# A change to a kernel

A Trainium2 kernel in raw Bass. Each change is traced through the code before it is run; then its result is given, and at the end why.

## The inputs

From the reference program:

~~~python
kernel_name = 'mk_lm_tower_d1_tok_ids256_r4_63e016'
~~~

The reference program's inputs, by name, type and shape:

~~~text
x: int32 [8, 512]
L0_tok_E0: float32 [25000, 75]
L0_tok_E1: float32 [25000, 75]
L0_tok_W0: float32 [75, 64]
L0_tok_b0: float32 [64]
L0_tok_W1: float32 [75, 64]
L0_tok_b1: float32 [64]
L0_tok_Wa: float32 [64, 1]
L0_tok_ba: float32 [1]
L0_attn_Q: float32 [8, 32, 64]
L0_attn_K: float32 [8, 32, 64]
L0_attn_VO: float32 [8, 64, 64]
L0_ffn_W1: float32 [64, 256]
L0_ffn_b1: float32 [256]
L0_ffn_Wg: float32 [256, 8]
L0_ffn_bg: float32 [8]
L0_ffn_Wd: float32 [8, 256, 64]
L0_ffn_bd: float32 [8, 64]
~~~

## The kernel

This version passes the check below. Parts that the changes do not touch are left out, as marked.

~~~python
from contextlib import ExitStack
import numpy as np
import concourse.bass as bass
from concourse import mybir
FP32 = mybir.dt.float32
FP32R = mybir.dt.float32r
INT32 = mybir.dt.int32
ALU = mybir.AluOpType
ACT = mybir.ActivationFunctionType
AX = mybir.AxisListType
B, T, C = 8, 512, 64
EMB = 75
H, R = 8, 32
HID, NE = 256, 8
P = 128
J = T // P
HG = P // R
G = H // HG
M = HID // P
NT = H * J
PAIRS = H // 2
PT = 2 * J
GR = 2 * PAIRS
QUAD = NT // GR
LEAD = 4
S_BANKS, ST_BANKS, SH_BANKS = 3, 2, 2
P_BUFS = 2 * QUAD
VOW = 2 * C + 2
EW = C + 1
EPS = 1e-5
EXP_LN = "natural_log_exp_and_others"
QO, KO, FO, WCOLS = 0, 256, 512, 768
FIRST, LAST = -17, GR * B + 15
BEFORE = (
    ("y1", 16), ("x_t", -8), ("vo30", 9), ("vo31", 9), ("e0_t", -14), ("e1_t", -14), ("vo00", 3), ("vo01", 3),
    ("x2_t", 12), ("row3", 4), ("vo10", 5), ("vo11", 5), ("row0", -2), ("vo20", 7), ("vo21", 7))
BEHIND = (
    ("row1", 0), ("q0", -8), ("k0", -8), ("y2", 17), ("row2", 2), ("y3", 18), ("p0", -13), ("p1", -13),
    ("q1", -4), ("k1", -4), ("hid0", 13), ("hid1", 13), ("gate", 14), ("y0", 15))
OTHERS = {
    "gather": -16, "logits": -12, "alpha": -11, "blend": -11, "moments0": -10, "power0": -10, "normal0": -9, "xa": -9,
    "moments1": 10, "power1": 10, "normal1": 11, "route": 15, "out": 20}
OTHERS.update({f"stack{h}": h - 6 for h in range(H)})
OTHERS.update({f"{name}{p}": 2 * p + at for name, at in (("parts", -2), ("shift", -2), ("ctx", 2), ("acc", 3)) for p in range(PAIRS)})
OTHERS.update({f"mix{j}": 16 + j for j in range(J)})
WHEN = {**dict(BEFORE + BEHIND), **OTHERS}
MOVED = {}
def due(s, name):
    return [b for b in range(B) if GR * b + WHEN[name] + MOVED.get((name, b), 0) == s]
def claims(s, table):
    return [(name, b) for name, _ in table for b in due(s, name)]
CLAIMS = [use for s in range(FIRST, LAST) for table in (BEFORE, BEHIND) for use in claims(s, table)]
PLACE = {use: n for n, use in enumerate(CLAIMS)}
LINKS = {"alpha": 3, "ln1": 4, "ln2": 4, "gate": 7}
def lm_tower(nc, tokens, emb, emb_WB, wa_row, ba_col, weights, vo, vo_last, fb1, Wg, bg_bd, WdT, out):
    ctx = ExitStack()
    with ctx:
        def sb(name, shape, dt=FP32):
            return ctx.enter_context(nc.sbuf_tensor(name, shape, dt))
        def pb(name):
            return ctx.enter_context(nc.psum_tensor(name, [P, 512], FP32))
        def sem(name):
            return ctx.enter_context(nc.semaphore(name))
# ... lines 64 to 83 left out
        rows_t = sb("rows_t", [EMB + 1, 2, T])
        proj_s = sb("proj_s", [P, J, 2, EW])
        lw = sb("lw", [P, J * 2, C])
        logit = sb("logit", [P, J, 2])
        lmax = sb("lmax", [P, J])
        alpha = sb("alpha", [P, J, 2])
        lsum = sb("lsum", [P, J])
        h_all = sb("h_all", [P, B, J, C])
# ... lines 92 to 98 left out
        xa = [sb(f"xa{n}", [P, J, C]) for n in range(2)]
        raw_q = [sb(f"raw_q{g}", [P, 2, T], FP32R) for g in range(G)]
        raw_k = [sb(f"raw_k{g}", [P, 2, T], FP32R) for g in range(G)]
        qst = [sb(f"qst{n}", [3 * R + 2, H, T], FP32R) for n in range(2)]
        kst = [sb(f"kst{n}", [3 * R + 2, H, T], FP32R) for n in range(2)]
# ... lines 104 to 110 left out
        zsum = sb("zsum", [P, J, C])
        h1 = [sb(f"h1{n}", [P, J, C]) for n in range(2)]
# ... lines 113 to 127 left out
        ctx_ps = pb("ctx_ps")
        sh_ps = [pb(f"sh_ps{n}") for n in range(SH_BANKS)]
        def bank(name, b):
            return sh_ps[PLACE[name, b] % SH_BANKS]
        emb_loaded, w_loaded, vo_loaded, late_loaded = sem("emb_loaded"), sem("w_loaded"), sem("vo_loaded"), sem("late_loaded")
        w_split, vox_ready, ident_ready, const_ready = sem("w_split"), sem("vox_ready"), sem("ident_ready"), sem("const_ready")
        ones_ready = sem("ones_ready")
        idx_loaded, idx_rest = sem("idx_loaded"), sem("idx_rest")
        rows_loaded = [sem(f"rows_loaded{j}") for j in range(J)]
        filled = {name: sem(f"filled_{name}") for name, _ in BEFORE + BEHIND}
        emptied = {name: sem(f"emptied_{name}") for name, _ in BEFORE + BEHIND}
        high_ready = {f"{w}{g}": sem(f"high_ready_{w}{g}") for w in "qk" for g in range(G)}
        wa_ready, alpha_in, alpha_exp, alpha_ready = sem("wa_ready"), sem("alpha_in"), sem("alpha_exp"), sem("alpha_ready")
        mixed, h_ready = sem("mixed"), sem("h_ready")
# ... lines 142 to 145 left out
        stacked = [sem(f"stacked{h}") for h in range(H)]
        s_done, max_done = sem("s_done"), sem("max_done")
        high_shift, shift_ready = sem("high_shift"), sem("shift_ready")
        shift_stored = [sem(f"shift_stored{p}") for p in range(PAIRS)]
        st_done, p_done, pv_done, ctx_read = sem("st_done"), sem("p_done"), sem("pv_done"), sem("ctx_read")
        rden_ready, zsum_ready, acc_done = sem("rden_ready"), sem("zsum_ready"), sem("acc_done")
        gate_in, gate_exp, coef_ready = sem("gate_in"), sem("gate_exp"), sem("coef_ready")
        res_ready, out_stored = sem("res_ready"), [sem(f"out_stored{n}") for n in range(2)]
        mix_step, tail_step, tail_mixed = sem("mix_step"), sem("tail_step"), sem("tail_mixed")
        link_sem = {name: sem(f"link_{name}") for name in LINKS}
        STACK = 6 * 16
        block = ctx.enter_context(nc.Block())
        def at_least(eng, sema, value):
            if value > 0:
                eng.wait_ge(sema, value)
        def stack_part(eng, b, h, dst, src, parts):
            g, r = h // HG, (h % HG) * R
            for slot, part in enumerate(parts):
                eng.dma_start(dst[b % 2][slot * R:(slot + 1) * R, h, :].bitcast(FP32),
                              src[g][r:r + R, part, :].bitcast(FP32)).then_inc(stacked[h], 16)
        def stack_queries(eng, b, h):
            eng.wait_ge(emptied[f"q{h // HG}"], b + 1)
            at_least(eng, st_done, NT * (b - 2) + PT * (h // 2 + 1))
            at_least(eng, s_done, NT * (b - 1) + J * (h + 1))
            stack_part(eng, b, h, qst, raw_q, (0, 1, 0))
        def stack_keys(eng, b, h):
            eng.wait_ge(emptied[f"k{h // HG}"], b + 1)
            at_least(eng, st_done, NT * (b - 2) + PT * (h // 2 + 1))
            at_least(eng, s_done, NT * (b - 1) + J * (h + 1))
            stack_part(eng, b, h, kst, raw_k, (0, 0, 1))
        def store_shift(sp, b, p):
            sp.wait_ge(emptied[f"row{p}"], b + 1)
            at_least(sp, st_done, NT * (b - 2) + PT * (p + 1))
            for part in range(2):
                sp.dma_start(qst[b % 2][3 * R + part:3 * R + part + 1, 2 * p:2 * p + 2, :].bitcast(FP32).rearrange("o h (c q) -> o (h c) q", q=P),
                             shift_t[p % 2][part * PT:(part + 1) * PT, :].bitcast(FP32)).then_inc(shift_stored[p], 16)
        def store_out(sp, b):
            if b == B - 1:
                sp.wait_ge(res_ready, J * b + J // 2)
                sp.wait_ge(tail_mixed, J // 2)
            else:
                sp.wait_ge(res_ready, J * (b + 1))
            sp.dma_start(out[b, :, :].rearrange("(p j) c -> p (j c)", j=J), res[b % 2][:, :, :].rearrange("p j c -> p (j c)")).then_inc(out_stored[b % 2], 16)
        @block.sync
        def _(sp):
            sp.dma_start(idx[:, 0, :], tokens[0, :].rearrange("(p j) -> p j", j=J)).then_inc(idx_loaded, 16)
            sp.dma_start(emb_w[:, :, 0:C], emb_WB).then_inc(emb_loaded, 16)
            sp.dma_start(wa[:, :], wa_row.to_broadcast([EMB + 1, C])).then_inc(emb_loaded, 16)
            sp.dma_start(ba[:, :], ba_col).then_inc(emb_loaded, 16)
            for half_ in range(2):
                sp.dma_start(w_raw[half_ * C:(half_ + 1) * C, :], weights).then_inc(w_loaded, 16)
            sp.dma_start(idx[:, 1:B, :], tokens[1:B, :].rearrange("b (p j) -> p b j", j=J)).then_inc(idx_rest, 16)
            sp.dma_start(vo_raw[:, :, :], vo).then_inc(vo_loaded, 16)
            for half_ in range(2):
                sp.dma_start(vo_base[half_ * C:(half_ + 1) * C, :, :].rearrange("d p c -> d (p c)"), vo_last[half_:half_ + 1, :].to_broadcast([C, PAIRS * C])).then_inc(vo_loaded, 16)
            sp.dma_start(fb1_s[:, :], fb1).then_inc(late_loaded, 16)
            sp.dma_start(wg[:, :, :], Wg.rearrange("(m p) e -> p m e", p=P)).then_inc(late_loaded, 16)
            sp.dma_start(bg_bd_s[:, :], bg_bd.to_broadcast([P, NE + NE * C])).then_inc(late_loaded, 16)
            sp.dma_start(wd[:, :, :], WdT.rearrange("(m p) f -> p m f", p=P)).then_inc(late_loaded, 16)
            for s in range(FIRST, LAST):
                for h in range(H):
                    for b in due(s, f"stack{h}"):
                        stack_queries(sp, b, h)
                        if b > 0:
                            stack_keys(sp, b, h)
                for p in range(PAIRS):
                    for b in due(s, f"shift{p}"):
                        store_shift(sp, b, p)
                for b in due(s, "out"):
                    store_out(sp, b)
            for n in range(2):
                sp.wait_ge(out_stored[n], 16 * (B // 2))
        EMB_ALL, W_ALL, VO_ALL, LATE_ALL = 16 * 3, 16 * 2, 16 * 3, 16 * 4
        GP = nc.gpsimd
        def gather(pool, b):
            pool.wait_ge(idx_loaded if b == 0 else idx_rest, 16)
            at_least(pool, filled["e1_t"], b - 1)
            for j in range(J):
                GP.indirect_dma_start(out=rows[b % 2][:, j, :], out_offset=None, in_=emb,
                                      in_offset=bass.IndirectOffsetOnAxis(ap=idx[:, b, j:j + 1], axis=0)
                                      ).then_inc(rows_loaded[j], 16)
        def mix_embeddings(pool, b):
            pool.wait_ge(alpha_ready, b + 1)
            aflat = alpha[:, :, :].rearrange("p j n -> p (j n)").unsqueeze(2).to_broadcast([P, 2 * J, C])
            GP.tensor_tensor(lw[:, :, :], proj_s[:, :, :, 0:C].rearrange("p j n c -> p (j n) c"), aflat, ALU.mult).then_inc(mixed, 1)
            pool.wait_ge(mixed, b + 1)
            w4 = lw[:, :, :].rearrange("p (j n) c -> p j n c", n=2)
            GP.tensor_tensor(h_all[:, b, :, :], w4[:, :, 0, :], w4[:, :, 1, :], ALU.add).then_inc(h_ready, 1)
        def inverse_std(pool, b, n):
            pool.wait_ge(var_ready[n], b + 1)
            GP.tensor_tensor(rstd[n][:, :], var[n][:, :], half[:, :], ALU.pow).then_inc(rstd_ready[n], 1)
        def copy_x(pool, b):
            pool.wait_ge(link_sem["ln1"], LINKS["ln1"] * b + 3)
            at_least(pool, pv_done, NT // 2 * (b - 1))
            GP.tensor_copy(xa[b % 2][:, :, 0:C - 1], sq[0][:, :, 0:C - 1]).then_inc(xa_ready, 1)
        def accumulate_heads(pool, b, p):
            pool.wait_ge(emptied[f"vo{p}0"], b + 1)
            pool.wait_ge(emptied[f"vo{p}1"], b + 1)
            zp = z[p % 2]
            at_least(pool, acc_done, PAIRS * b + p)
            GP.tensor_tensor(zsum[:, :, :], zp[:, :, 0, :], zp[:, :, 1, :], ALU.add).then_inc(zsum_ready, 1)
            pool.wait_ge(zsum_ready, PAIRS * b + p + 1)
            if p == 0:
                at_least(pool, res_ready, J * (b - 1))
                before = h_all[:, b, :, :]
            else:
                before = h1[b % 2][:, :, :]
            GP.tensor_tensor(h1[b % 2][:, :, :], before, zsum[:, :, :], ALU.add).then_inc(acc_done, 1)
        def mix(pool, b, j):
            last = b == B - 1
            if last and j % 2:
                return
            pool.wait_ge(emptied[f"y{j}"], b + 1)
            pool.wait_ge(coef_ready, b + 1)
            before = J * b + (j // 2 if last else j)
            k = 4 * before
            if j == 0:
                at_least(pool, out_stored[b % 2], 16 * (b // 2))
            at_least(pool, res_ready, before)
            cb = coef[b % 2][:, j, :].unsqueeze(2).to_broadcast([P, NE, C])
            GP.tensor_tensor(yc[:, :, :], yb[:, j % 2, :, :], cb, ALU.mult).then_inc(mix_step, 1)
            pool.wait_ge(mix_step, k + 1)
            GP.tensor_tensor(yc[:, 0:4, :], yc[:, 0:4, :], yc[:, 4:8, :], ALU.add).then_inc(mix_step, 1)
            pool.wait_ge(mix_step, k + 2)
            GP.tensor_tensor(yc[:, 0:2, :], yc[:, 0:2, :], yc[:, 2:4, :], ALU.add).then_inc(mix_step, 1)
            pool.wait_ge(mix_step, k + 3)
            GP.tensor_tensor(yc[:, 0, :], yc[:, 0, :], yc[:, 1, :], ALU.add).then_inc(mix_step, 1)
            pool.wait_ge(mix_step, k + 4)
            GP.tensor_tensor(res[b % 2][:, j, :], yc[:, 0, :], h1[b % 2][:, j, :], ALU.add).then_inc(res_ready, 1)
        @block.gpsimd
        def _(pool):
            GP.memset(ident[:, :], 0.0).then_inc(ident_ready, 1)
            pool.wait_ge(ident_ready, 1)
            GP.affine_select(out=ident[:, :], in_=ident[:, :], compare_op=ALU.not_equal, fill=1.0, base=0,
                             pattern=[[-1, P]], channel_multiplier=1).then_inc(ident_ready, 1)
            GP.iota(rank[:, :], pattern=[[-1, NE]], base=NE, channel_multiplier=0,
                    allow_small_or_imprecise_dtypes=True).then_inc(const_ready, 1)
            GP.memset(half[:, :], -0.5).then_inc(const_ready, 1)
            pool.wait_ge(const_ready, 2)
            GP.memset(rows_t[C:EMB + 1, :, :], 1.0).then_inc(const_ready, 1)
            for s in range(FIRST, LAST):
                for j in range(J):
                    for b in due(s, f"mix{j}"):
                        mix(pool, b, j)
                for b in due(s, "power0"):
                    inverse_std(pool, b, 0)
                for b in due(s, "power1"):
                    inverse_std(pool, b, 1)
                for b in due(s, "xa"):
                    copy_x(pool, b)
                for p in range(PAIRS):
                    for b in due(s, f"acc{p}"):
                        accumulate_heads(pool, b, p)
                for b in due(s, "blend"):
                    mix_embeddings(pool, b)
                for b in due(s, "gather"):
                    gather(pool, b)
        AC = nc.scalar
        def exp_probs(act, b, t):
            act.wait_ge(st_done, NT * b + t + 1)
            at_least(act, pv_done, NT // 2 * b + t // 2 - P_BUFS // 2 + 1)
            AC.activation(prob[:, t % P_BUFS, :], st_ps[t % ST_BANKS][:, :], ACT.Exp, scale=-1.0).then_inc(p_done, 1)
        def rows_out(act, b, n):
            act.wait_ge(filled[f"e{n}_t"], b + 1)
            at_least(act, filled[f"p{n}"], b)
            AC.activation(rows_t[0:EMB, n, :], bank(f"e{n}_t", b)[0:EMB, :], ACT.Copy).then_inc(emptied[f"e{n}_t"], 1)
        def proj_out(act, b, n):
            act.wait_ge(filled[f"p{n}"], b + 1)
            at_least(act, mixed, b)
            AC.activation(proj_s[:, :, n, :], bank(f"p{n}", b)[:, 0:J * EW].rearrange("p (j c) -> p j c", c=EW), ACT.Copy).then_inc(emptied[f"p{n}"], 1)
        def alpha_weights(act, b):
            act.wait_ge(alpha_in, b + 1)
            AC.activation(alpha[:, :, :], logit[:, :, :], ACT.Exp).then_inc(alpha_exp, 1)
        def x_out(act, b, n):
            name = ("x_t", "x2_t")[n]
            act.wait_ge(filled[name], b + 1)
            if n == 0:
                at_least(act, filled["k1"], b)
            else:
                at_least(act, filled["hid1"], b)
            AC.activation(xt[n][:, :], bank(name, b)[:, :], ACT.Copy).then_inc(emptied[name], 1)
        def split_high(act, b, g, which):
            name = f"{which}{g}"
            raw, scale = (raw_q, -1.0 / C ** 0.5) if which == "q" else (raw_k, 1.0)
            act.wait_ge(filled[name], b + 1)
            for h in range(g * HG, (g + 1) * HG):
                at_least(act, stacked[h], STACK * b)
            AC.activation(raw[g][:, 0, :], bank(name, b)[:, :], ACT.Copy, scale=scale).then_inc(high_ready[name], 1)
        def row_out(act, b, p):
            act.wait_ge(filled[f"row{p}"], b + 1)
            if p >= 2:
                act.wait_ge(shift_stored[p - 2], 32 * (b + 1))
            else:
                at_least(act, shift_stored[p + 2], 32 * b)
            AC.activation(shift_t[p % 2][:, :], bank(f"row{p}", b)[0:2 * PT, 0:P], ACT.Copy).then_inc(emptied[f"row{p}"], 1)
        def ctx_out(act, b, p):
            act.wait_ge(pv_done, NT // 2 * b + J * (p + 1))
            if p >= 2:
                act.wait_ge(filled[f"vo{p - 2}1"], b + 1)
            else:
                at_least(act, filled[f"vo{p + 2}1"], b)
            AC.activation(ctx_s[p % 2][:, :], ctx_ps[:, :], ACT.Copy).then_inc(ctx_read, 1)
        def gelu(act, b, m):
            act.wait_ge(filled[f"hid{m}"], b + 1)
            at_least(act, filled["y3"], b)
            AC.activation(hid[:, m, :], bank(f"hid{m}", b)[:, :], ACT.Gelu, bias=fb1_s[:, m:m + 1]).then_inc(emptied[f"hid{m}"], 1)
        def gate_weights(act, b):
            act.wait_ge(gate_in, b + 1)
            AC.activation(ge[:, :, :], gd[:, :, :], ACT.Exp).then_inc(gate_exp, 1)
        @block.scalar
        def _(act):
            act.preload_act_table_set(EXP_LN)
            act.wait_ge(const_ready, 3)
            for s in range(FIRST, LAST):
                if 0 <= s < GR * B:
                    for t in range(QUAD):
                        exp_probs(act, s // GR, s % GR * QUAD + t)
                for b in due(s, "x_t"):
                    x_out(act, b, 0)
                for n in range(2):
                    for b in due(s, f"e{n}_t"):
                        rows_out(act, b, n)
                for b in due(s, "x2_t"):
                    x_out(act, b, 1)
                for p in (3, 0):
                    for b in due(s, f"row{p}"):
                        row_out(act, b, p)
                for p in range(PAIRS):
                    for b in due(s, f"ctx{p}"):
                        ctx_out(act, b, p)
                for p in (1, 2):
                    for b in due(s, f"row{p}"):
                        row_out(act, b, p)
                for b in due(s, "logits"):
                    alpha_weights(act, b)
                for g in range(G):
                    for which in "qk":
                        for b in due(s, f"{which}{g}"):
                            split_high(act, b, g, which)
                            if b == 0 and which == "k":
                                for h in range(g * HG, (g + 1) * HG):
                                    stack_keys(act, b, h)
                for n in range(2):
                    for b in due(s, f"p{n}"):
                        proj_out(act, b, n)
                for b in due(s, "hid0"):
                    if b == 0:
                        act.wait_ge(late_loaded, LATE_ALL)
                    for m in range(M):
                        gelu(act, b, m)
                    act.preload_act_table_set(EXP_LN)
                for b in due(s, "gate"):
                    gate_weights(act, b)
        def links(dve, name, b, before=0):
            count = [before]
            def link(ins):
                count[0] += 1
                ins.then_inc(link_sem[name], 1)
                assert count[0] <= LINKS[name]
            def after():
                dve.wait_ge(link_sem[name], LINKS[name] * b + count[0])
            return link, after
        V = nc.vector
        def wide(small, n):
            return small.unsqueeze(2).to_broadcast([P, J, n])
        def row_max(dve, b, n):
            dve.wait_ge(s_done, NT * b + n + 1)
            V.tensor_reduce(neg_max[:, n:n + 1], s_ps[(NT * b + n) % S_BANKS][:, :], AX.X, ALU.min).then_inc(max_done, 1)
        def logit_offsets(dve, b):
            link, after = links(dve, "alpha", b)
            dve.wait_ge(emptied["p0"], b + 1)
            dve.wait_ge(emptied["p1"], b + 1)
            logits = proj_s[:, :, :, C]
            link(V.tensor_reduce(lmax[:, :], logits, AX.X, ALU.max))
            after()
            at_least(dve, alpha_exp, b)
            V.tensor_tensor(logit[:, :, :], logits, wide(lmax[:, :], 2), ALU.subtract).then_inc(alpha_in, 1)
        def alpha_norm(dve, b):
            link, after = links(dve, "alpha", b, 1)
            dve.wait_ge(alpha_exp, b + 1)
            link(V.tensor_reduce(lsum[:, :], alpha[:, :, :], AX.X, ALU.add))
            after()
            link(V.reciprocal(lsum[:, :], lsum[:, :]))
            after()
            V.tensor_tensor(alpha[:, :, :], alpha[:, :, :], wide(lsum[:, :], 2), ALU.mult).then_inc(alpha_ready, 1)
        def source(b, n):
            return h_all[:, b, :, :] if n == 0 else h1[b % 2][:, :, :]
        def moments(dve, b, n):
            link, after = links(dve, f"ln{n + 1}", b)
            if n == 0:
                dve.wait_ge(h_ready, b + 1)
            else:
                dve.wait_ge(acc_done, PAIRS * (b + 1))
            for j in range(J):
                last = V.bn_stats(stats[n][:, j, :], source(b, n)[:, j, :])
            link(last)
            after()
            for j in range(J):
                last = V.bn_aggr(mv[n][:, j, :], stats[n][:, j, :])
            link(last)
            after()
            V.tensor_scalar(var[n][:, :], mv[n][:, :, 1], EPS, None, ALU.add).then_inc(var_ready[n], 1)
# ... lines 448 to 458 left out
        def low_part(dve, b, n):
            links(dve, f"ln{n + 1}", b, 4)[1]()
            V.tensor_tensor(xs[n][:, :, C:2 * C], sq[n][:, :, :], xs[n][:, :, 0:C].bitcast(FP32), ALU.subtract).then_inc(xs_ready[n], 1)
        def split_low(dve, b, g, which):
            name = f"{which}{g}"
            raw, scale = (raw_q, -1.0 / C ** 0.5) if which == "q" else (raw_k, 1.0)
            dve.wait_ge(high_ready[name], b + 1)
            V.scalar_tensor_tensor(raw[g][:, 1, :], bank(name, b)[:, :], scale, raw[g][:, 0, :].bitcast(FP32), ALU.mult, ALU.subtract).then_inc(emptied[name], 1)
        def shift_parts(dve, b, p):
            dve.wait_ge(max_done, NT * b + PT * (p + 1))
            if p >= 2:
                dve.wait_ge(filled[f"row{p - 2}"], b + 1)
            else:
                at_least(dve, filled[f"row{p + 2}"], b)
            nm = neg_max[:, PT * p:PT * (p + 1)]
            V.tensor_copy(shift_s[p % 2][:, 0, :], nm).then_inc(high_shift, 1)
            dve.wait_ge(high_shift, PAIRS * b + p + 1)
            V.tensor_tensor(shift_s[p % 2][:, 1, :], nm, shift_s[p % 2][:, 0, :].bitcast(FP32), ALU.subtract).then_inc(shift_ready, 1)
        def normalise_heads(dve, b, p, u):
            name = f"vo{p}{u}"
            dve.wait_ge(filled[name], b + 1)
            ps = bank(name, b)[:, 0:2 * VOW].rearrange("p (c w) -> p c w", w=VOW)
            own = rden[:, 2 * p + u, :, :]
            V.reciprocal(own, ps[:, :, 2 * C:2 * C + 2]).then_inc(rden_ready, 1)
            dve.wait_ge(rden_ready, 2 * (PAIRS * b + p) + u + 1)
            at_least(dve, acc_done, PAIRS * b + p - 1)
            V.tensor_tensor(z[p % 2][:, 2 * u:2 * u + 2, :, :], ps[:, :, 0:2 * C].rearrange("p c (h e) -> p c h e", e=C),
                            own.unsqueeze(3).to_broadcast([P, 2, 2, C]), ALU.mult).then_inc(emptied[name], 1)
        def gate_logits(dve, b):
            link, after = links(dve, "gate", b)
            dve.wait_ge(filled["gate"], b + 1)
            ps = bank("gate", b)[:, 0:J * NE].rearrange("p (j e) -> p j e", e=NE)
            V.tensor_tensor(gl[:, :, :], ps, bg_bd_s[:, 0:NE].unsqueeze(1).to_broadcast([P, J, NE]), ALU.add).then_inc(emptied["gate"], 1)
            dve.wait_ge(emptied["gate"], b + 1)
            link(V.tensor_reduce(gmax[:, :], gl[:, :, :], AX.X, ALU.max))
            after()
            V.tensor_tensor(gd[:, :, :], gl[:, :, :], wide(gmax[:, :], NE), ALU.subtract).then_inc(gate_in, 1)
# ... lines 496 to 505 left out
        def route(dve, b):
            link, after = links(dve, "gate", b, 5)
            dve.wait_ge(gate_exp, b + 1)
            link(V.tensor_reduce(gsum[:, :], ge[:, :, :], AX.X, ALU.add))
            after()
            link(V.reciprocal(gp[:, :], gsum[:, :]))
            after()
            at_least(dve, res_ready, J * (b - 1))
            V.tensor_tensor(coef[b % 2][:, :, :], geq[:, :, :], wide(gp[:, :], NE), ALU.mult).then_inc(coef_ready, 1)
        def y_out(dve, b, j):
            dve.wait_ge(filled[f"y{j}"], b + 1)
            if b < B - 1 or j < 2:
                at_least(dve, res_ready, J * b + j - 1)
            elif j % 2 == 0:
                dve.wait_ge(res_ready, J * b + j // 2)
            else:
                dve.wait_ge(tail_mixed, j // 2)
            V.tensor_tensor(yb[:, j % 2, :, :].rearrange("p e c -> p (e c)"), bank(f"y{j}", b)[:, :], bg_bd_s[:, NE:], ALU.add).then_inc(emptied[f"y{j}"], 1)
        def tail_mix(dve, j):
            b = B - 1
            y = yb[:, j % 2, :, :]
            steps = 4 * (j // 2)
            dve.wait_ge(emptied[f"y{j}"], B)
            if j == 1:
                dve.wait_ge(coef_ready, B)
                dve.wait_ge(out_stored[b % 2], 16 * (b // 2))
            V.tensor_tensor(y, y, coef[b % 2][:, j, :].unsqueeze(2).to_broadcast([P, NE, C]), ALU.mult).then_inc(tail_step, 1)
            dve.wait_ge(tail_step, steps + 1)
            V.tensor_tensor(yb[:, j % 2, 0:4, :], yb[:, j % 2, 0:4, :], yb[:, j % 2, 4:8, :], ALU.add).then_inc(tail_step, 1)
            dve.wait_ge(tail_step, steps + 2)
            V.tensor_tensor(yb[:, j % 2, 0:2, :], yb[:, j % 2, 0:2, :], yb[:, j % 2, 2:4, :], ALU.add).then_inc(tail_step, 1)
            dve.wait_ge(tail_step, steps + 3)
            V.tensor_tensor(yb[:, j % 2, 0, :], yb[:, j % 2, 0, :], yb[:, j % 2, 1, :], ALU.add).then_inc(tail_step, 1)
            dve.wait_ge(tail_step, steps + 4)
            V.tensor_tensor(res[b % 2][:, j, :], yb[:, j % 2, 0, :], h1[b % 2][:, j, :], ALU.add).then_inc(tail_mixed, 1)
        @block.vector
        def _(dve):
            for n in range(2):
                V.memset(kst[n][3 * R:3 * R + 2, :, :].bitcast(FP32), -1.0).then_inc(ones_ready, 1)
                V.memset(xa[n][:, :, C - 1:C], 1.0).then_inc(ones_ready, 1)
            V.memset(vox[:, :, :], 0.0).then_inc(vox_ready, 1)
            dve.wait_ge(emb_loaded, EMB_ALL)
            V.tensor_tensor(wa_prod[:, :, :], emb_w[:, :, 0:C], wa[:, :].unsqueeze(1).to_broadcast([EMB + 1, 2, C]), ALU.mult).then_inc(wa_ready, 1)
            dve.wait_ge(wa_ready, 1)
            V.tensor_reduce(wa_sum[:, :], wa_prod[:, :, :], AX.X, ALU.add).then_inc(wa_ready, 1)
            dve.wait_ge(wa_ready, 2)
            V.tensor_scalar(emb_w[:, :, C], wa_sum[:, :], ba[:, 0:1], None, ALU.add).then_inc(wa_ready, 1)
            dve.wait_ge(w_loaded, W_ALL)
            V.tensor_copy(w_hi[:, :], w_raw[:, :]).then_inc(w_split, 1)
# ... lines 555 to 559 left out
            for d in range(2):
                rows_ = slice(d * C, (d + 1) * C)
                V.tensor_tensor(vox[rows_, :, d * C:(d + 1) * C], vo_raw[rows_, :, :], vo_base[rows_, :, :], ALU.subtract).then_inc(vox_ready, 1)
                V.tensor_copy(vox[:, :, 2 * C + d:2 * C + d + 1], ident[:, (d + 1) * C - 1:(d + 1) * C].unsqueeze(1).to_broadcast([P, PAIRS, 1])).then_inc(vox_ready, 1)
            for s in range(FIRST, LAST):
                for q in range(QUAD):
# ... lines 566 to 570 left out
                            for b in due(s, f"parts{p}"):
                                shift_parts(dve, b, p)
                for p in range(PAIRS):
                    for u in range(2):
                        for b in due(s, f"vo{p}{u}"):
                            normalise_heads(dve, b, p, u)
                for b in due(s, "y1"):
                    y_out(dve, b, 1)
                    if b == B - 1:
                        tail_mix(dve, 1)
                for b in due(s, "route"):
                    rank_tops(dve, b)
                    route(dve, b)
# ... lines 584 to 589 left out
                    normalise(dve, b, 1)
                    low_part(dve, b, 1)
                for b in due(s, "moments1"):
                    moments(dve, b, 1)
                for b in due(s, "alpha"):
                    alpha_norm(dve, b)
                for b in due(s, "moments0"):
                    moments(dve, b, 0)
                for g in range(G):
                    for which in "qk":
                        for b in due(s, f"{which}{g}"):
                            split_low(dve, b, g, which)
                for b in due(s, "gate"):
                    if b == 0:
                        dve.wait_ge(late_loaded, LATE_ALL)
                        dve.wait_ge(const_ready, 2)
                    gate_logits(dve, b)
                for j in (0, 2, 3):
# ... lines 608 to 611 left out
        PE = nc.tensor
        claimed = []
        def claim(pe, name, b):
            n = PLACE[name, b]
            assert len(claimed) == n
            claimed.append((name, b))
            if n >= SH_BANKS:
                prev, prev_b = CLAIMS[n - SH_BANKS]
                pe.wait_ge(emptied[prev], prev_b + 1)
        def scores(pe, b, n):
            h, c = divmod(n, J)
            k = NT * b + n
            if c == 0:
                pe.wait_ge(stacked[h], STACK * (b + 1))
            at_least(pe, max_done, k - S_BANKS + 1)
            PE.matmul(s_ps[k % S_BANKS][:, :], qst[b % 2][0:3 * R, h, c * P:(c + 1) * P], kst[b % 2][0:3 * R, h, :],
                      start=True, stop=True).then_inc(s_done, 1)
        def scores_t(pe, b, t):
            p, c, d = t // PT, (t % PT) // 2, t % 2
            h = 2 * p + d
            if t % PT == 0:
                pe.wait_ge(shift_stored[p], 32 * (b + 1))
            at_least(pe, p_done, NT * b + t - ST_BANKS + 1)
            PE.matmul(st_ps[t % ST_BANKS][:, :], kst[b % 2][:, h, c * P:(c + 1) * P], qst[b % 2][:, h, :],
                      start=True, stop=True).then_inc(st_done, 1)
        def context(pe, b, m):
            p, c = divmod(m, J)
            if m == 0:
                pe.wait_ge(xa_ready, b + 1)
            if c == 0:
                at_least(pe, ctx_read, PAIRS * b + p)
            pe.wait_ge(p_done, NT * b + 2 * m + 2)
            for d in range(2):
                last = PE.matmul(ctx_ps[d * C:(d + 1) * C, :], xa[b % 2][:, c, :], prob[:, (2 * m + d) % P_BUFS, :],
                                 start=(c == 0), stop=(c == J - 1))
            last.then_inc(pv_done, 1)
        def transposes(pe, name, b, pieces, rows_):
            claim(pe, name, b)
            for j, piece in enumerate(pieces):
                last = PE.transpose(bank(name, b)[0:rows_, j * P:(j + 1) * P], piece, ident[:, :])
            last.then_inc(filled[name], 1)
        def embed_t(pe, b, n):
            name = f"e{n}_t"
            claim(pe, name, b)
            for j in range(J):
                if n == 0:
                    pe.wait_ge(rows_loaded[j], 16 * (b + 1))
                last = PE.transpose(bank(name, b)[0:EMB, j * P:(j + 1) * P], rows[b % 2][:, j, n * EMB:(n + 1) * EMB], ident[:, :])
            last.then_inc(filled[name], 1)
        def embed_proj(pe, b, n):
            name = f"p{n}"
            claim(pe, name, b)
            pe.wait_ge(emptied[f"e{n}_t"], b + 1)
            for j in range(J):
                last = PE.matmul(bank(name, b)[:, j * EW:(j + 1) * EW], rows_t[:, n, j * P:(j + 1) * P], emb_w[:, n, :], start=True, stop=True)
            last.then_inc(filled[name], 1)
        def two_pass(out_ap, o, moving):
            PE.matmul(out_ap, w_hi[:, o:o + P], moving, start=True, stop=False)
            return PE.matmul(out_ap, w_lo[:, o:o + P], moving, start=False, stop=True)
        def project_qk(pe, b, g, which):
            name = f"{which}{g}"
            claim(pe, name, b)
            pe.wait_ge(emptied["x_t"], b + 1)
            two_pass(bank(name, b)[:, :], (QO if which == "q" else KO) + g * P, xt[0][:, :]).then_inc(filled[name], 1)
        def shift_row(pe, b, p):
            pe.wait_ge(shift_ready, PAIRS * b + p + 1)
            transposes(pe, f"row{p}", b, [shift_s[p % 2][:, :, :].bitcast(FP32).rearrange("p a t -> p (a t)")], 2 * PT)
        def project_out(pe, b, p, u):
            name = f"vo{p}{u}"
            claim(pe, name, b)
            pe.wait_ge(ctx_read, PAIRS * b + p + 1)
            for c in range(2):
                q = (2 * u + c) * P
                last = PE.matmul(bank(name, b)[:, c * VOW:(c + 1) * VOW], ctx_s[p % 2][:, q:q + P], vox[:, p, :], start=True, stop=True)
            last.then_inc(filled[name], 1)
        def hidden(pe, b, m):
            name = f"hid{m}"
            claim(pe, name, b)
            pe.wait_ge(emptied["x2_t"], b + 1)
            two_pass(bank(name, b)[:, :], FO + m * P, xt[1][:, :]).then_inc(filled[name], 1)
        def gate(pe, b):
            claim(pe, "gate", b)
            for m in range(M):
                pe.wait_ge(emptied[f"hid{m}"], b + 1)
            for j in range(J):
                for m in range(M):
                    last = PE.matmul(bank("gate", b)[:, j * NE:(j + 1) * NE], hid[:, m, j * P:(j + 1) * P], wg[:, m, :],
                                     start=(m == 0), stop=(m == M - 1))
            last.then_inc(filled["gate"], 1)
        def experts(pe, b, j):
            name = f"y{j}"
            claim(pe, name, b)
            for m in range(M):
                last = PE.matmul(bank(name, b)[:, :], hid[:, m, j * P:(j + 1) * P], wd[:, m, :], start=(m == 0), stop=(m == M - 1))
            last.then_inc(filled[name], 1)
        def next_layer_in(pe, b, n):
            pe.wait_ge(xs_ready[n], b + 1)
            transposes(pe, ("x_t", "x2_t")[n], b, [xs[n][:, j, :].bitcast(FP32) for j in range(J)], P)
        @block.tensor
        def _(pe):
            pe.wait_ge(ident_ready, 2)
            pe.wait_ge(const_ready, 3)
            pe.wait_ge(wa_ready, 3)
            for s in range(FIRST, LAST):
                if s == 0:
                    pe.wait_ge(ones_ready, 4)
                for q in range(QUAD):
                    b, n = divmod(QUAD * (s + LEAD) - 1 + q, NT)
                    if 0 <= b < B:
                        scores(pe, b, n)
                    if q == 0 and 0 <= s < GR * B:
                        for t in range(2):
                            scores_t(pe, s // GR, s % GR * QUAD + t)
                    if q == 1 and 1 <= s <= GR * B:
                        context(pe, (s - 1) // GR, (s - 1) % GR * 2)
                if 0 <= s < GR * B:
                    for t in range(2, QUAD):
                        scores_t(pe, s // GR, s % GR * QUAD + t)
                for b in due(s, "y1"):
                    experts(pe, b, 1)
                for b in due(s, "x_t"):
                    next_layer_in(pe, b, 0)
                for u in range(2):
                    for b in due(s, f"vo3{u}"):
                        project_out(pe, b, 3, u)
                for n in range(2):
                    for b in due(s, f"e{n}_t"):
                        embed_t(pe, b, n)
                for u in range(2):
                    for b in due(s, f"vo0{u}"):
                        if b == 0 and u == 0:
                            pe.wait_ge(vox_ready, 5)
# ... lines 744 to 754 left out
                    for b in due(s, f"vo2{u}"):
                        project_out(pe, b, 2, u)
                if 1 <= s <= GR * B:
                    context(pe, (s - 1) // GR, (s - 1) % GR * 2 + 1)
                for b in due(s, "row1"):
                    shift_row(pe, b, 1)
                for which in "qk":
                    for b in due(s, f"{which}0"):
                        if b == 0:
                            pe.wait_ge(w_split, 2)
                        project_qk(pe, b, 0, which)
                for b in due(s, "y2"):
                    experts(pe, b, 2)
                for b in due(s, "row2"):
                    shift_row(pe, b, 2)
                for b in due(s, "y3"):
                    experts(pe, b, 3)
                for n in range(2):
                    for b in due(s, f"p{n}"):
                        embed_proj(pe, b, n)
                for which in "qk":
                    for b in due(s, f"{which}1"):
                        project_qk(pe, b, 1, which)
                for m in range(M):
                    for b in due(s, f"hid{m}"):
                        hidden(pe, b, m)
# ... lines 781 to 786 left out
def kernel(x, L0_tok_E0, L0_tok_E1, L0_tok_W0, L0_tok_b0, L0_tok_W1, L0_tok_b1, L0_tok_Wa, L0_tok_ba,
# ... lines 788 to 792 left out
    VO = np.asarray(L0_attn_VO).reshape(PAIRS, 2, C, C)
# ... lines 794 to 808 left out
    aps = {n: nc.dram_tensor(n, v.shape, mybir.dt.from_np(v.dtype), kind="ExternalInput").ap() for n, v in arrays.items()}
    out = nc.dram_tensor("out", (B, T, C), FP32, kind="ExternalOutput").ap()
# ... lines 811 to 814 left out
~~~

## The check

Each version is built for the chip and then run in the instruction-level simulator with its race detector on. The run must end, and the outputs must be finite and agree with the reference within bounds. A version can fail by a data race, a semaphore race, a deadlock, NaN or inf, wrong values, a read of memory that it has not written, or a refusal by the build. The simulator fills memory that was never written with NaN and refuses most reads of bytes that still belong to an earlier tile.

## Change 1, to the kernel above

~~~diff
--- before.py
+++ after.py
@@ -29,22 +29,25 @@
 EW = C + 1
 EPS = 1e-5
 EXP_LN = "natural_log_exp_and_others"
+GELU = "gelu_and_others"
 QO, KO, FO, WCOLS = 0, 256, 512, 768
-FIRST, LAST = -17, GR * B + 15
+FIRST, LAST = -19, GR * B + 15
 BEFORE = (
-    ("y1", 16), ("x_t", -8), ("vo30", 9), ("vo31", 9), ("e0_t", -14), ("e1_t", -14), ("vo00", 3), ("vo01", 3),
+    ("x_t", -8), ("vo30", 9), ("vo31", 9), ("y1", 16), ("e0_t", -14), ("e1_t", -14), ("vo00", 3), ("vo01", 3),
     ("x2_t", 12), ("row3", 4), ("vo10", 5), ("vo11", 5), ("row0", -2), ("vo20", 7), ("vo21", 7))
 BEHIND = (
-    ("row1", 0), ("q0", -8), ("k0", -8), ("y2", 17), ("row2", 2), ("y3", 18), ("p0", -13), ("p1", -13),
+    ("row1", 0), ("row2", 2), ("q0", -8), ("k0", -8), ("y2", 17), ("y3", 18), ("p0", -13), ("p1", -13),
     ("q1", -4), ("k1", -4), ("hid0", 13), ("hid1", 13), ("gate", 14), ("y0", 15))
 OTHERS = {
-    "gather": -16, "logits": -12, "alpha": -11, "blend": -11, "moments0": -10, "power0": -10, "normal0": -9, "xa": -9,
+    "gather": -18, "logits": -12, "alpha": -11, "blend": -11, "moments0": -10, "power0": -10, "normal0": -9, "xa": -9,
     "moments1": 10, "power1": 10, "normal1": 11, "route": 15, "out": 20}
 OTHERS.update({f"stack{h}": h - 6 for h in range(H)})
 OTHERS.update({f"{name}{p}": 2 * p + at for name, at in (("parts", -2), ("shift", -2), ("ctx", 2), ("acc", 3)) for p in range(PAIRS)})
 OTHERS.update({f"mix{j}": 16 + j for j in range(J)})
 WHEN = {**dict(BEFORE + BEHIND), **OTHERS}
-MOVED = {}
+MOVED = {(name, 1): 3 for name in ("e0_t", "e1_t", "p0", "p1", "logits")}
+MOVED.update({(name, 1): 2 for name in ("alpha", "blend", "moments0", "power0", "normal0", "xa", "x_t", "q0", "k0")})
+MOVED["y1", B - 2] = 1
 def due(s, name):
     return [b for b in range(B) if GR * b + WHEN[name] + MOVED.get((name, b), 0) == s]
 def claims(s, table):
@@ -131,7 +134,7 @@
             return sh_ps[PLACE[name, b] % SH_BANKS]
         emb_loaded, w_loaded, vo_loaded, late_loaded = sem("emb_loaded"), sem("w_loaded"), sem("vo_loaded"), sem("late_loaded")
         w_split, vox_ready, ident_ready, const_ready = sem("w_split"), sem("vox_ready"), sem("ident_ready"), sem("const_ready")
-        ones_ready = sem("ones_ready")
+        ones_ready, minus_ready = sem("ones_ready"), sem("minus_ready")
         idx_loaded, idx_rest = sem("idx_loaded"), sem("idx_rest")
         rows_loaded = [sem(f"rows_loaded{j}") for j in range(J)]
         filled = {name: sem(f"filled_{name}") for name, _ in BEFORE + BEHIND}
@@ -158,21 +161,27 @@
         def at_least(eng, sema, value):
             if value > 0:
                 eng.wait_ge(sema, value)
-        def stack_part(eng, b, h, dst, src, parts):
-            g, r = h // HG, (h % HG) * R
-            for slot, part in enumerate(parts):
-                eng.dma_start(dst[b % 2][slot * R:(slot + 1) * R, h, :].bitcast(FP32),
-                              src[g][r:r + R, part, :].bitcast(FP32)).then_inc(stacked[h], 16)
-        def stack_queries(eng, b, h):
-            eng.wait_ge(emptied[f"q{h // HG}"], b + 1)
+        def stack_rows(eng, b, h, dst, src, slot, part):
+            r = (h % HG) * R
+            eng.dma_start(dst[b % 2][slot * R:(slot + 1) * R, h, :].bitcast(FP32),
+                          src[h // HG][r:r + R, part, :].bitcast(FP32)).then_inc(stacked[h], 16)
+        def stack_free(eng, b, h):
             at_least(eng, st_done, NT * (b - 2) + PT * (h // 2 + 1))
             at_least(eng, s_done, NT * (b - 1) + J * (h + 1))
-            stack_part(eng, b, h, qst, raw_q, (0, 1, 0))
+        def stack_queries(eng, b, h):
+            stack_free(eng, b, h)
+            eng.wait_ge(high_ready[f"q{h // HG}"], b + 1)
+            stack_rows(eng, b, h, qst, raw_q, 0, 0)
+            stack_rows(eng, b, h, qst, raw_q, 2, 0)
+            eng.wait_ge(emptied[f"q{h // HG}"], b + 1)
+            stack_rows(eng, b, h, qst, raw_q, 1, 1)
         def stack_keys(eng, b, h):
+            stack_free(eng, b, h)
+            eng.wait_ge(high_ready[f"k{h // HG}"], b + 1)
+            stack_rows(eng, b, h, kst, raw_k, 0, 0)
+            stack_rows(eng, b, h, kst, raw_k, 1, 0)
             eng.wait_ge(emptied[f"k{h // HG}"], b + 1)
-            at_least(eng, st_done, NT * (b - 2) + PT * (h // 2 + 1))
-            at_least(eng, s_done, NT * (b - 1) + J * (h + 1))
-            stack_part(eng, b, h, kst, raw_k, (0, 0, 1))
+            stack_rows(eng, b, h, kst, raw_k, 2, 1)
         def store_shift(sp, b, p):
             sp.wait_ge(emptied[f"row{p}"], b + 1)
             at_least(sp, st_done, NT * (b - 2) + PT * (p + 1))
@@ -206,7 +215,7 @@
                 for h in range(H):
                     for b in due(s, f"stack{h}"):
                         stack_queries(sp, b, h)
-                        if b > 0:
+                        if b > 0 or h >= HG:
                             stack_keys(sp, b, h)
                 for p in range(PAIRS):
                     for b in due(s, f"shift{p}"):
@@ -219,18 +228,19 @@
         GP = nc.gpsimd
         def gather(pool, b):
             pool.wait_ge(idx_loaded if b == 0 else idx_rest, 16)
-            at_least(pool, filled["e1_t"], b - 1)
+            at_least(pool, filled["e1_t"], b)
             for j in range(J):
                 GP.indirect_dma_start(out=rows[b % 2][:, j, :], out_offset=None, in_=emb,
                                       in_offset=bass.IndirectOffsetOnAxis(ap=idx[:, b, j:j + 1], axis=0)
                                       ).then_inc(rows_loaded[j], 16)
-        def mix_embeddings(pool, b):
-            pool.wait_ge(alpha_ready, b + 1)
+        def mix_embeddings(eng, b):
+            eng.wait_ge(alpha_ready, b + 1)
+            ops = GP if b > 0 else nc.vector
             aflat = alpha[:, :, :].rearrange("p j n -> p (j n)").unsqueeze(2).to_broadcast([P, 2 * J, C])
-            GP.tensor_tensor(lw[:, :, :], proj_s[:, :, :, 0:C].rearrange("p j n c -> p (j n) c"), aflat, ALU.mult).then_inc(mixed, 1)
-            pool.wait_ge(mixed, b + 1)
+            ops.tensor_tensor(lw[:, :, :], proj_s[:, :, :, 0:C].rearrange("p j n c -> p (j n) c"), aflat, ALU.mult).then_inc(mixed, 1)
+            eng.wait_ge(mixed, b + 1)
             w4 = lw[:, :, :].rearrange("p (j n) c -> p j n c", n=2)
-            GP.tensor_tensor(h_all[:, b, :, :], w4[:, :, 0, :], w4[:, :, 1, :], ALU.add).then_inc(h_ready, 1)
+            ops.tensor_tensor(h_all[:, b, :, :], w4[:, :, 0, :], w4[:, :, 1, :], ALU.add).then_inc(h_ready, 1)
         def inverse_std(pool, b, n):
             pool.wait_ge(var_ready[n], b + 1)
             GP.tensor_tensor(rstd[n][:, :], var[n][:, :], half[:, :], ALU.pow).then_inc(rstd_ready[n], 1)
@@ -238,19 +248,20 @@
             pool.wait_ge(link_sem["ln1"], LINKS["ln1"] * b + 3)
             at_least(pool, pv_done, NT // 2 * (b - 1))
             GP.tensor_copy(xa[b % 2][:, :, 0:C - 1], sq[0][:, :, 0:C - 1]).then_inc(xa_ready, 1)
-        def accumulate_heads(pool, b, p):
-            pool.wait_ge(emptied[f"vo{p}0"], b + 1)
-            pool.wait_ge(emptied[f"vo{p}1"], b + 1)
+        def accumulate_heads(eng, b, p):
+            eng.wait_ge(emptied[f"vo{p}0"], b + 1)
+            eng.wait_ge(emptied[f"vo{p}1"], b + 1)
+            ops = GP if b < B - 1 or p < PAIRS - 1 else nc.vector
             zp = z[p % 2]
-            at_least(pool, acc_done, PAIRS * b + p)
-            GP.tensor_tensor(zsum[:, :, :], zp[:, :, 0, :], zp[:, :, 1, :], ALU.add).then_inc(zsum_ready, 1)
-            pool.wait_ge(zsum_ready, PAIRS * b + p + 1)
+            at_least(eng, acc_done, PAIRS * b + p)
+            ops.tensor_tensor(zsum[:, :, :], zp[:, :, 0, :], zp[:, :, 1, :], ALU.add).then_inc(zsum_ready, 1)
+            eng.wait_ge(zsum_ready, PAIRS * b + p + 1)
             if p == 0:
-                at_least(pool, res_ready, J * (b - 1))
+                at_least(eng, res_ready, J * (b - 1))
                 before = h_all[:, b, :, :]
             else:
                 before = h1[b % 2][:, :, :]
-            GP.tensor_tensor(h1[b % 2][:, :, :], before, zsum[:, :, :], ALU.add).then_inc(acc_done, 1)
+            ops.tensor_tensor(h1[b % 2][:, :, :], before, zsum[:, :, :], ALU.add).then_inc(acc_done, 1)
         def mix(pool, b, j):
             last = b == B - 1
             if last and j % 2:
@@ -284,22 +295,28 @@
             pool.wait_ge(const_ready, 2)
             GP.memset(rows_t[C:EMB + 1, :, :], 1.0).then_inc(const_ready, 1)
             for s in range(FIRST, LAST):
+                for b in due(s, "power1"):
+                    inverse_std(pool, b, 1)
                 for j in range(J):
                     for b in due(s, f"mix{j}"):
                         mix(pool, b, j)
                 for b in due(s, "power0"):
                     inverse_std(pool, b, 0)
-                for b in due(s, "power1"):
-                    inverse_std(pool, b, 1)
                 for b in due(s, "xa"):
                     copy_x(pool, b)
                 for p in range(PAIRS):
                     for b in due(s, f"acc{p}"):
-                        accumulate_heads(pool, b, p)
+                        if b < B - 1 or p < PAIRS - 1:
+                            accumulate_heads(pool, b, p)
                 for b in due(s, "blend"):
-                    mix_embeddings(pool, b)
+                    if b > 0:
+                        mix_embeddings(pool, b)
                 for b in due(s, "gather"):
                     gather(pool, b)
+                    if b == 0:
+                        for n in range(2):
+                            GP.memset(kst[n][3 * R:3 * R + 2, :, :].bitcast(FP32), -1.0).then_inc(minus_ready, 1)
+                            pool.wait_ge(minus_ready, n + 1)
         AC = nc.scalar
         def exp_probs(act, b, t):
             act.wait_ge(st_done, NT * b + t + 1)
@@ -360,11 +377,14 @@
                 if 0 <= s < GR * B:
                     for t in range(QUAD):
                         exp_probs(act, s // GR, s % GR * QUAD + t)
+                if s == GR * B - 1:
+                    act.preload_act_table_set(GELU)
                 for b in due(s, "x_t"):
                     x_out(act, b, 0)
                 for n in range(2):
                     for b in due(s, f"e{n}_t"):
-                        rows_out(act, b, n)
+                        if b > 0 or n == 0:
+                            rows_out(act, b, n)
                 for b in due(s, "x2_t"):
                     x_out(act, b, 1)
                 for p in (3, 0):
@@ -382,8 +402,8 @@
                     for which in "qk":
                         for b in due(s, f"{which}{g}"):
                             split_high(act, b, g, which)
-                            if b == 0 and which == "k":
-                                for h in range(g * HG, (g + 1) * HG):
+                            if b == 0 and g == 0 and which == "k":
+                                for h in range(HG):
                                     stack_keys(act, b, h)
                 for n in range(2):
                     for b in due(s, f"p{n}"):
@@ -541,7 +561,6 @@
         @block.vector
         def _(dve):
             for n in range(2):
-                V.memset(kst[n][3 * R:3 * R + 2, :, :].bitcast(FP32), -1.0).then_inc(ones_ready, 1)
                 V.memset(xa[n][:, :, C - 1:C], 1.0).then_inc(ones_ready, 1)
             V.memset(vox[:, :, :], 0.0).then_inc(vox_ready, 1)
             dve.wait_ge(emb_loaded, EMB_ALL)
@@ -574,6 +593,14 @@
                     for u in range(2):
                         for b in due(s, f"vo{p}{u}"):
                             normalise_heads(dve, b, p, u)
+                for b in due(s, "acc3"):
+                    if b == B - 1:
+                        accumulate_heads(dve, b, PAIRS - 1)
+                for b in due(s, "e1_t"):
+                    if b == 0:
+                        dve.wait_ge(const_ready, 3)
+                        dve.wait_ge(filled["e1_t"], 1)
+                        V.tensor_copy(rows_t[0:EMB, 1, :], bank("e1_t", 0)[0:EMB, :]).then_inc(emptied["e1_t"], 1)
                 for b in due(s, "y1"):
                     y_out(dve, b, 1)
                     if b == B - 1:
@@ -593,6 +620,8 @@
                     moments(dve, b, 1)
                 for b in due(s, "alpha"):
                     alpha_norm(dve, b)
+                    if b == 0:
+                        mix_embeddings(dve, b)
                 for b in due(s, "moments0"):
                     moments(dve, b, 0)
                 for g in range(G):
@@ -710,11 +739,10 @@
         @block.tensor
         def _(pe):
             pe.wait_ge(ident_ready, 2)
-            pe.wait_ge(const_ready, 3)
-            pe.wait_ge(wa_ready, 3)
             for s in range(FIRST, LAST):
                 if s == 0:
-                    pe.wait_ge(ones_ready, 4)
+                    pe.wait_ge(ones_ready, 2)
+                    pe.wait_ge(minus_ready, 2)
                 for q in range(QUAD):
                     b, n = divmod(QUAD * (s + LEAD) - 1 + q, NT)
                     if 0 <= b < B:
@@ -727,13 +755,13 @@
                 if 0 <= s < GR * B:
                     for t in range(2, QUAD):
                         scores_t(pe, s // GR, s % GR * QUAD + t)
-                for b in due(s, "y1"):
-                    experts(pe, b, 1)
                 for b in due(s, "x_t"):
                     next_layer_in(pe, b, 0)
                 for u in range(2):
                     for b in due(s, f"vo3{u}"):
                         project_out(pe, b, 3, u)
+                for b in due(s, "y1"):
+                    experts(pe, b, 1)
                 for n in range(2):
                     for b in due(s, f"e{n}_t"):
                         embed_t(pe, b, n)
@@ -758,6 +786,8 @@
                     context(pe, (s - 1) // GR, (s - 1) % GR * 2 + 1)
                 for b in due(s, "row1"):
                     shift_row(pe, b, 1)
+                for b in due(s, "row2"):
+                    shift_row(pe, b, 2)
                 for which in "qk":
                     for b in due(s, f"{which}0"):
                         if b == 0:
@@ -765,12 +795,13 @@
                         project_qk(pe, b, 0, which)
                 for b in due(s, "y2"):
                     experts(pe, b, 2)
-                for b in due(s, "row2"):
-                    shift_row(pe, b, 2)
                 for b in due(s, "y3"):
                     experts(pe, b, 3)
                 for n in range(2):
                     for b in due(s, f"p{n}"):
+                        if b == 0 and n == 0:
+                            pe.wait_ge(const_ready, 3)
+                            pe.wait_ge(wa_ready, 3)
                         embed_proj(pe, b, n)
                 for which in "qk":
                     for b in due(s, f"{which}1"):
~~~

### Trace

1. The hunks in order.
- Tables: `GELU` is new, FIRST becomes -19, y1 and row2 move in the claim order, gather goes to -18. MOVED delays batch 1's embedding chain by 3 or 2 steps and y1 of batch 6 by 1.
- `minus_ready` is new. It takes over the kst rows 96:98 memset, now on GpSimd.
- Stacking: the high-part DMAs wait on `high_ready`, the low part on `emptied`. SP takes keys for h >= 4 of batch 0.
- `gather` waits `filled["e1_t"] >= b`.
- Blend of batch 0, head sum 3 of batch 7 and the e1_t copy of batch 0 go to VectorE.
- GpSimd: power1 moves before mix. ScalarE: GELU preload at s=63.
- TensorE: the start waits move to p0, and y1 and row2 are reordered.

2. Does TensorE still meet `assert len(claimed) == n`? BEFORE now begins x_t, vo30, vo31, y1, e0_t; the TensorE loop has x_t, vo3u, y1, e{n}_t. BEHIND has row1, row2, q0, k0, y2, y3, p0, p1; the loop matches. The assert holds on the printed parts.

3. Batch 1 by hand (GR=8): e_t at -3, p at -2, logits and alpha both at -1, blend -1, moments0 and power0 at 0, normal0 and xa at 1, x_t, q0, k0 at 2, q1 and k1 still at 4. Logits and alpha used to be a step apart. Could `alpha_norm` precede `logit_offsets` on VectorE and wait for ever on `alpha_exp >= 2`? The `logit_offsets` call is not printed. Six lines are missing before `normalise(dve, b, 1)`: the normal0 loop would take three, the normal1 header one, and two fit a logits loop. The four missing after `for j in (0, 2, 3):` fit y_out and tail_mix. This points to logits before alpha, but it is an inference; no printed line shows a cycle.

4. With that order: `proj_out` of batch 1 runs at -2, VectorE posts `alpha_in`=2, ScalarE's step -1 posts `alpha_exp`=2, and alpha_norm gives `alpha_ready`=2. GpSimd blends. moments0 at step 0 gets `h_ready`=2, power0 follows, and xs is ready at step 1 before x_t at step 2.

5. Step 2 banks: claims run p0(1), p1(1), row1(0), x_t(1), e0(2), e1(2), row2(0), q0(1), k0(1). Each waits on the second before it: x_t on p1(1), e0 on row1, e1 on x_t, row2 on e0, q0 on e1, k0 on row2. ScalarE empties x_t, e0, e1, then row2, the same order. row2 needs VectorE's parts2, whose `max_done >= 24` comes from score 23 at this step's q=0. No cycle.

6. SP at step 2 takes stack0 of batch 1 before shift2 of batch 0. Its waits need q0/k0 of step 2, and nothing in that step needs shift2: scores_t first asks `shift_stored[2]` at t=16, s=4. Scores n=32 fall at s=4, q=1, after stack0. That closes.

7. Stacking: `stack_rows` reads part 0 after `high_ready` and part 1 after `emptied`, which split_low posts. Low-part computation and high-part DMAs only share reads. Six DMAs still give 96 = STACK. Can batch b+1 increments meet batch b's wait? split_high of b+1 first waits `stacked[h] >= 96*(b+1)` before posting `high_ready`, so no. Destination reuse keeps both `stack_free` waits. For batch 0, h=4 keys go at s=-2, after k1 at -4; score n=16 falls at s=0, q=1.

8. Gather: batch 1 at -10 waits e1_t count 1 (step -14); batch 2 at -2 waits count 2 (step -3); batch 3 at 6 waits count 3 (step 2). It is stricter than before, and the increments on `rows_loaded[j]` no longer overlap between batches, which the Trainium skill's DMA page warns about.

9. kst rows 96:98: GpSimd memsets both at step -18, and TensorE waits `minus_ready, 2` at s=0. Earlier `scores` read only `0:3 * R`, 96 rows. The first full-height read is scores_t at s=0. `ones_ready` now counts the two xa memsets, matching 2.

10. Removed TensorE waits: before p0 only e_t transposes run, using ident (`ident_ready, 2`) and rows (`rows_loaded`). emb_w column C and the ones row of rows_t are first read in p0, after `const_ready, 3` and `wa_ready, 3`.

11. The e1_t copy on VectorE: a [75,512] PSUM read is legal there. `const_ready, 3` orders the memset of rows 64:76, `filled["e1_t"], 1` the transposes. ScalarE skips only b=0, n=1. Its batch 1 copy waits `filled["p1"] >= 1`, and p1 waited on `emptied["e1_t"] >= 1`, so the two posters of that semaphore are ordered.

12. Blend 0 on VectorE: `mixed`=1 separates the two operations and moments0 waits `h_ready`=1. Can GpSimd's batch 1 increment intrude? It needs `alpha_ready`=2, which VectorE posts after that moments0 wait. lw and alpha are therefore free too.

13. acc3 of batch 7 (s=65): VectorE waits `acc_done >= 31`, reached only after GpSimd's acc2 at 63, so zsum and h1 are free. It posts zsum_ready 32 and waits for it, then acc_done 32, which moments1 awaits. It follows normalise_heads of vo30/vo31 in the same step.

14. Step 65, batch 6: y1 waits `res_ready >= 24`; y2 later waits 25, from mix0 at 64; mix1 at 65 follows y1. Claims y0, vo30, vo31, y1, y2 wait on predecessors already emptied. At 66 power1 precedes mix2; it needs moments1 at 66, and y3, which waits for mix1, stands after that. No cycle.

15. GELU preload at s=63 follows the last exp_probs. The next ACT.Exp is gate 7 at 70, after the EXP_LN preload at 69; Copy is in every set by the skill's ScalarE page, which also names `gelu_and_others`.

16. No fault is established. The riskiest new access is batch 1's shortened alpha chain, resting on the partly unseen VectorE order; the printed lines that bind it are `dve.wait_ge(alpha_exp, b + 1)` and `act.wait_ge(alpha_in, b + 1)`. The data accesses of the moved blend close with `eng.wait_ge(mixed, b + 1)`. The forecast is a pass, with a deadlock as the residual risk.

Verdict before the run: it passes the check (chance of passing: 87 in 100).

### Result

The version passed the check. It also gave the right result on a Trainium2 chip.

## Why change 1 passed

A near version failed with a semaphore race:

~~~text
SemaphoreRace: PE (I-5057) waits for semaphore $112 rows_loaded0 >= 32, which can be met by Pool (I-1066) (incremented it to 32) and also by Pool (I-1082) (incremented it to 48): on hardware the wait may pass after either.
~~~

From that version to this one:

~~~diff
--- before.py
+++ after.py
@@ -229,5 +229,5 @@
         def gather(pool, b):
             pool.wait_ge(idx_loaded if b == 0 else idx_rest, 16)
-            at_least(pool, filled["e1_t"], b - 1)
+            at_least(pool, filled["e1_t"], b)
             for j in range(J):
                 GP.indirect_dma_start(out=rows[b % 2][:, j, :], out_offset=None, in_=emb,
~~~

The weakest place is `rows_loaded[j]`, counted through all batches by TensorE's `pe.wait_ge(rows_loaded[j], 16 * (b + 1))`. For batch 1 that is 32, so gather 2's increment to 48 must stay behind it or behind gather 1's increment to 32.

In the earlier kernel GpSimd's program order held it back. Blend 1 ran at step -3, and its `alpha_ready` wait needs batch 1's transposes to be over; gather 2 ran at 0. Here `MOVED` puts batch 1's transposes at -3 and its blend at -1, while gather 2 runs at -2, ahead of that blend. Only gather's own wait is left: `at_least(pool, filled["e1_t"], b)` asks for 2, posted after TensorE has passed all its batch 1 row waits.

The near version asked for `b - 1`, that is 1, already met by batch 0. Its message names `rows_loaded0 >= 32` and increments to 32 and 48; likely these are gathers 1 and 2. Gather 1 would still sit behind power0 of batch 0 (both at -10, power0 first), and gathers from 3 on behind the previous blend.

The rule, that an increment a wait did not count must be ordered after that wait or after the increments it counted, fits the message. The Trainium skill's DMA page gives the related hazard of two DMAs in flight sharing a semaphore. The near version on a chip: not run.

The trace in hindsight. The forecast was right. Step 8 decided it: its counts 1, 2, 3 and steps -10, -2, 6 are correct. It is false in "no longer overlap between batches": in the earlier kernel they did not overlap, since blend b-1 at 8b-19 preceded gather b at 8b-16. The trace missed that gather 2 now precedes blend 1, and step 16 ranked the alpha chain riskiest instead.

Step 14 is false in "predecessors already emptied": y1 of batch 6 waits on vo30 of batch 7 and y2 of batch 6 on vo31 of batch 7, both emptied in that same step 65.

Step 7's `stacked` reason is sufficient; `stack_free`'s `s_done` wait also orders TensorE's wait before the next batch's increments.

Step 3 guessed at unprinted VectorE order; the result settles that no deadlock follows.

To carry over. When a schedule change moves a producer ahead of an instruction whose wait used to hold it back on the same queue, check for each batch that an explicit wait keeps its next semaphore increment behind the consumer's previous wait or behind the increments which that wait counted.
